# A change to a kernel

A Trainium2 kernel in raw Bass. Each change is traced through the code before it is run; then its result is given, and at the end why.

## The kernel

This version passes the check below. Parts that the changes do not touch are left out, as marked.

~~~python
import math
from contextlib import ExitStack
import concourse.bass as bass
from concourse import mybir
P = 128
ALU = mybir.AluOpType
ACT = mybir.ActivationFunctionType
AX = mybir.AxisListType
F32 = mybir.dt.float32
BF16 = mybir.dt.bfloat16
U8 = mybir.dt.uint8
I32 = mybir.dt.int32
LN_EPS = 1e-5
NORM_EPS = 1e-12
# ... lines 15 to 19 left out
def gnn_stack(nc, x_d, adj_d, Qw, Qb, Kw, Kb, Vw, Vb, a_rel, Pw, Pb, w_k, w_q, W2, a2, out_d):
    N, D = x_d.shape
    NT = N // P
    H = a_rel.shape[2]
    DM = Qw.shape[1]
    DC = DM // P
    REL = 2
    E = w_k.shape[1]
    HALF = 512
    TW = 2 * HALF
    NB = N // TW
    PARTS = 3
    DA = D + 1
    DX = D + 2
    RING = 16
    BLOCKS = N // HALF
    PER_HEAD = BLOCKS * NT
    SLOTS = 6
    TRIO = 3
    MAIN, DEN = 6, 7
    BLKS = 4
    NINE = PARTS * PARTS
    STAGED = 16
    TB = HALF // P
    HB = NT // 2
# ... lines 45 to 48 left out
    with ctx:
        def sb(name, shape, dt=F32):
            return ctx.enter_context(nc.sbuf_tensor(name, shape, dt))
        big = sb("big", [P, NT * N])
        mask = sb("mask", [P, NT, N], U8)
        x = sb("x_nat", [P, NT, D])
        h = sb("h_nat", [P, NT, DX])
        hT = sb("hT", [P, N])
        work = sb("work", [P, NT, D])
# ... lines 58 to 64 stand in the diff
        op_r = sb("op_r", [P, 2, N], BF16)
        wall = sb("wall", [DA, NQ])
        arel = sb("arel", [P, REL, 2 * DC, H])
        pb = sb("pb", [P, D])
        wkq = sb("wkq", [P, 2 * E])
        w2 = sb("w2", [D, D])
        w2T = sb("w2T", [D, D])
        a12 = sb("a12", [D, 2])
        w2c = sb("w2c", [D, DX])
# ... lines 74 to 80 left out
        vrow = part(2 * N).rearrange("p (b n) -> p b n", b=2)
# ... lines 82 to 88 left out
        tab2 = part(3 * NT).rearrange("p (q t) -> p q t", t=NT)
# ... lines 90 to 93 left out
        SW = 32
# ... lines 95 to 97 left out
        accT = outT[:, 0, :]
        blk = outT[:, 1, :].rearrange("p (b n) -> p b n", b=BLKS)
# ... lines 100 to 110 left out
        out2T = outT[:, 0, :]
        vrow2 = outT[:, 2, :]
        half2 = outT[:, 1, :].rearrange("p (c n) -> p c n", c=BLOCKS)
        W2R = 8
        at[0] = H // 2 * N
        w2ring = part(W2R * N).rearrange("p (r n) -> p r n", r=W2R)
# ... lines 117 to 124 left out
        def home(t):
            return t if t < FIRST else FIRST + (t - FIRST) % ROUND
# ... lines 127 to 132 stand in the diff
        qT, kT = op_l[:, 0, :], op_r[:, 0, :]
        y = sb("y_nat", [P, NT, D])
        wflat = work[:, :, :].rearrange("p t d -> p (t d)")
# ... lines 136 to 143 stand in the diff
        v2 = y[:, :, :]
        den_t = y[:, :, :].rearrange("p t d -> p (t d)").rearrange("p (b n) -> p b n", b=2)
# ... lines 146 to 148 left out
        lhs3 = part(N)
        rden = part(N)
        rdis = part(N)
# ... lines 152 to 162 left out
        ps = ctx.enter_context(nc.psum_tensor("ps", [P, 8, HALF], F32))
# ... lines 164 to 168 left out
        names = """x_in w_in a_in l12_in staged0 staged1 vrow_in0 vrow_in1 vrow2 rows_out out_done ids ids2
            ones dve_chain adj_turned adj_copied ln_var ln_std h_ready h_turned hT_ready
# ... lines 171 to 177 stand in the diff
            mirrored sums z_turned th_in th h3_ready h2_ready beta_ready s2_scaled v_ready h_dot coef_ready
            h_scaled g_turned g_read g_read_b""".split()
# ... lines 180 to 184 left out
        def bc(v, n=D):
            return v.unsqueeze(2).to_broadcast([P, NT, n])
        TILES0 = H * PER_HEAD
        BY_ROW = H * BLOCKS - 2
        UNITS = TILES0 // 4 * 3
        LATER = [("adj", n) for n in range(2 * FIRST, 2 * NT)] + [("value", t) for t in range(NT)]
        ORDER = []
# ... lines 192 to 195 left out
        VISITS = -(-len(ORDER) // TRIO)
# ... lines 197 to 279 left out
        for jt in range(1, NT):
# ... lines 281 to 308 left out
        def _(pool):
# ... lines 310 to 327 left out
            pool.wait_ge(s["h_turned"], 1)
# ... lines 329 to 332 left out
            def normalise(n):
                i0 = n % BLOCKS * HALF
                pool.wait_ge(s["main_free"], n + 1)
                pool.wait_ge(rrow_in[n % 2], 16 * (n // 2 + 1))
                dst = accT[:, i0:i0 + HALF] if n < BLOCKS else blk[:, n % BLKS, :]
                pool.tensor_tensor(dst, blk[:, n % BLKS, :], rrow[:, n % 2, :], ALU.mult).then_inc(s["normed"], 1)
# ... lines 339 to 342 left out
            for k in range(TILES0):
# ... lines 344 to 352 left out
                if k % PER_HEAD == 40 and head + 1 < H:
                    if head + 1 == EARLY:
                        pool.wait_ge(s["vals_read"], NT)
# ... lines 356 to 370 stand in the diff
                    pool.wait_ge(s["logs"], 2 * k + 2)
                    pool.tensor_tensor(wB[:, u, :], wB[:, u, :], wA[:, u, :], ALU.subtract).then_inc(s["ratio"], 1)
                if k >= 1:
                    u = (k - 1) % NW
                    pool.wait_ge(s["l2"], k)
                    pool.tensor_tensor(wD[:, u, :], wD[:, u, :], wC[:, u, :], ALU.subtract).then_inc(s["art"], 1)
            hf = h[:, :, 0:D]
            pool.wait_ge(s["beta_ready"], 1)
            pool.tensor_tensor(y[:, :, :], z[:, :, 0:D], bc(stat[:, 0, :]), ALU.mult).then_inc(s["s2_scaled"], 1)
            pool.wait_ge(s["v_ready"], 1)
            pool.tensor_tensor(work[:, :, :], hf, y[:, :, :], ALU.mult).then_inc(s["h_dot"], 1)
            pool.wait_ge(s["coef_ready"], 1)
            pool.tensor_tensor(work[:, :, :], hf, bc(stat[:, 4, :]), ALU.mult).then_inc(s["h_scaled"], 1)
        @block.vector
        def _(dve):
            chain = [0]
            def link(ins):
                chain[0] += 1
                ins.then_inc(s["dve_chain"], 1)
                dve.wait_ge(s["dve_chain"], chain[0])
            def ts(out, in_, s1, s2, o0, o1=None):
                if o1 is None:
                    return dve.tensor_scalar(out, in_, s1, None, o0)
                return dve.tensor_scalar(out, in_, s1, s2, o0, o1)
            def tt(out, a, b, op):
                return dve.tensor_tensor(out, a, b, op)
            roots = [0]
            def root(dst, var, of=slice(0, NT)):
                ts(stat[:, 4, of], var, 1.0, None, ALU.mult).then_inc(s["ln_var"], 1)
# ... lines 400 to 449 left out
            dve.tensor_copy(wall[:, :], ps[0:DA, 7, 0:NQ]).then_inc(s["wall_ready"], 1)
# ... lines 451 to 491 left out
            for dst, src in ((wide_l, slot_l), (wide_r, slot_r)):
                dve.tensor_copy(dst, src.unsqueeze(2).to_broadcast([P, NT, P // SW, SW])).then_inc(s["slots_built"], 1)
# ... lines 494 to 498 left out
            def select(k):
# ... lines 500 to 502 left out
                if k < PER_HEAD and k % NT == 0:
                    dve.wait_ge(s["adj_copied"], 2 * TB * (k // NT + 1))
                dve.copy_predicated(ring[:, k % RING, :], mask[:, jt, i0:i0 + HALF], ps[:, slot("tile", k), :])\
                    .then_inc(s["selected"], 1)
            def reciprocal_row(n):
# ... lines 508 to 510 left out
                dve.reciprocal(rden0[:, b, :], rden0[:, 2 + b, :]).then_inc(s["rden_ready"], 1)
            def add_block(n):
                i0 = n % BLOCKS * HALF
                dve.wait_ge(s["normed"], n + 1)
                if n >= 2 * BLOCKS:
                    dve.wait_ge(s["added"], n - 2 * BLOCKS + 1)
                dve.tensor_tensor(accT[:, i0:i0 + HALF], accT[:, i0:i0 + HALF], blk[:, n % BLKS, :], ALU.add)\
# ... lines 518 to 524 stand in the diff
                    reciprocal_row(k // NT - 1)
                if k % NT == 12 and BLOCKS <= k // NT - 2 < BY_ROW:
                    add_block(k // NT - 2)
                if k == TILES0 // 2:
                    dve.wait_ge(s["l12_in"], 16 * 7)
# ... lines 530 to 575 stand in the diff
                q_part = kq_part[:, c, :].rearrange("p (t e) -> p t e", t=NT)[:, :, E:2 * E]
                dve.tensor_copy(q_slot[:, :, n * E:(n + 1) * E], q_part)
                r = dve.tensor_copy(q_slot[:, :, P // 2 + n * E:P // 2 + (n + 1) * E], q_part)
            r.then_inc(s["q_slots"], 1)
            link(tt(kq_rem, kq, kq, ALU.mult))
            link(dve.reduce_sum(stat[:, 0:2, :].rearrange("p a t -> p (a t)"), kq_rem.rearrange("p (m e) -> p m e", e=E), AX.X))
            dve.reduce_max(small[:, 0:2], stat[:, 0:2, :].rearrange("p a t -> p (a t)").rearrange("p (t w) -> p w t", w=2),
                           AX.X).then_inc(s["mx_done"], 1)
            dve.wait_ge(s["big_ready"], 1)
            link(dve.reduce_max(small[0:1, 2:4], ps[0:1, 6, 0:2 * P].rearrange("p (w n) -> p w n", w=2), AX.X))
            tt(small[0:1, 4:5], small[0:1, 2:3], small[0:1, 3:4], ALU.mult).then_inc(s["big_b"], 1)
            dve.wait_ge(s["kq_t"], 1)
            dve.tensor_copy(qT[0:E2, :].rearrange("p (b n) -> p b n", b=2), psb[0:E2, 0:2, :]).then_inc(s["kq_ready"], 1)
            dve.wait_ge(s["kq_t"], 2)
            dve.tensor_copy(kT[0:E2, 0:TW], psb[0:E2, 2, :]).then_inc(s["kq_ready"], 1)
            dve.wait_ge(s["big_s"], 1)
            ts(small[:, 6:7], ps[:, 6, 2 * P:2 * P + 1], -1.0, None, ALU.mult).then_inc(s["big_bias"], 1)
            for k in range(n1):
# ... lines 594 to 596 left out
                tt(e, e, mask[:, jt, b * TW:(b + 1) * TW], ALU.mult).then_inc(s["e_masked"], 1)
            def take_y(n, c):
                dve.wait_ge(s["y_turned"], n * BLOCKS + c + 1)
                v = ps[:, c, :].rearrange("p (t d) -> p t d", d=P)
                of = slice(c * TB, (c + 1) * TB)
                per_row = stat[:, 3, of]
                link(dve.reduce_sum(work[:, of, :], v.rearrange("p t (w d) -> p t d w", w=2), AX.X))
                if n == 0:
                    link(dve.reciprocal(per_row, work[:, of, D - 1]))
                    link(tt(Y[0][:, of, 1:D], work[:, of, 0:D - 1], per_row.unsqueeze(2).to_broadcast([P, TB, D - 1]),
                            ALU.mult))
                    link(dve.reduce_sum(stat[:, 2, of], Y[0][:, of, 1:D], AX.X))
                    ts(Y[0][:, of, 0:1].rearrange("p t o -> p (t o)"), stat[:, 2, of], -1.0, None, ALU.mult)\
                        .then_inc(s["y_ready"], 1)
# ... lines 611 to 616 stand in the diff
                if n < 2:
                    dve.wait_ge(s["y_ready"], (n + 1) * BLOCKS)
                    link(dve.scalar_tensor_tensor(x[:, :, :], Y[n], (1.0, 0.5)[n], x[:, :, :], ALU.mult, ALU.add))
            for c in range(BLOCKS):
                of = slice(c * TB, (c + 1) * TB)
# ... lines 622 to 628 left out
            dve.reduce_max(small[:, 0:1], s2v[:, 1, :], AX.X).then_inc(s["mx_done"], 1)
            dve.wait_ge(s["mx_read"], 2)
            dve.reduce_max(small[0:1, 20:21], ps[0:1, 4, 3 * P:4 * P], AX.X).then_inc(s["mxrow"], 1)
            dve.wait_ge(s["mxb"], 2)
            link(dve.tensor_copy(small[:, 40:41], ps[:, 4, 3 * P - 1:3 * P]))
            link(ts(s2v[:, 1, :], s2v[:, 1, :], small[:, 40:41], None, ALU.subtract))
            ts(tab2[:, 1, :], s2v[:, 1, :], 1.0 - SLOPE, None, ALU.mult)
            ts(tab2[:, 2, :], s2v[:, 1, :], SLOPE, None, ALU.mult).then_inc(s["tab_in"], 1)
            dve.wait_ge(s["tab_ready"], 2)
# ... lines 638 to 660 stand in the diff
            dve.wait_ge(s["x2"], 2)
            link(dve.scalar_tensor_tensor(x[:, :, :], work[:, :, :], 1.0, x[:, :, :], ALU.subtract, ALU.add))
            layer_norm("h3_ready")
            dve.wait_ge(s["h3_ready"], 1)
            link(tt(work[:, :, :], h[:, :, 0:D], h[:, :, 0:D], ALU.mult))
            link(dve.reduce_sum(h[:, :, DA:DX].rearrange("p t o -> p (t o)"), work[:, :, :], AX.X))
            for v in range(2):
# ... lines 668 to 674 stand in the diff
            top2 = (1.0 - 1e-5) ** 2
            for k in range(n3 + LAG_M):
# ... lines 677 to 685 left out
                if k < n3:
# ... lines 687 to 690 left out
                    ts(wD[:, u, :], ps[:, 0, :], BALL_EPS, top2, ALU.max, ALU.mult).then_inc(s["den_c"], 1)
# ... lines 692 to 764 left out
        def _(act):
# ... lines 766 to 786 left out
            for kind, t in PROLOGUE:
# ... lines 788 to 800 left out
                elif kind == "tab":
# ... lines 802 to 804 left out
                    act.activation(mT[:, :], ps[:, 7, 0:P], ACT.Copy).then_inc(s["m_copied"], 1)
                elif kind == "slots":
# ... lines 807 to 811 left out
                    act.activation(splitT[:, 2 * HALF:], psb[:, 7, HALF:], ACT.Copy).then_inc(s["split_copied"], 1)
            def main_out(n):
                act.wait_ge(s["products"], (n + 1) * NT // 2)
                if n >= BLKS:
# ... lines 816 to 818 left out
                    else:
                        act.wait_ge(s["added"], m - BLOCKS + 1)
                act.activation(blk[:, n % BLKS, :], ps[:, MAIN, :], ACT.Copy).then_inc(s["main_free"], 1)
            def den_out(n):
                act.wait_ge(s["denned"], (n + 1) * NT // 4)
# ... lines 824 to 829 stand in the diff
                    if kind == "tile":
                        act.wait_ge(s["crossed"], k + 1)
                        act.activation(ps[:, at_slot, :], ps[:, at_slot, :], ACT.Relu, scale=-1.0).then_inc(s["relus"], 1)
                    elif kind == "adj":
                        adj_out(k, at_slot)
# ... lines 835 to 851 stand in the diff
            act.wait_ge(s["big_bias"], 1)
            for k in range(n1):
                (jt, b), p2 = TILES1[k], k % 2
                act.wait_ge(s["e_scores"], k + 1)
                act.activation(eT[:, jt, b * TW:(b + 1) * TW], ps[:, 2 * p2:2 * p2 + 2, :].rearrange("p b n -> p (b n)"),
                               ACT.Exp, bias=small[:, 6:7], scale=1.0 / math.sqrt(E)).then_inc(s["e_exp"], 1)
            def y_out(n, c):
# ... lines 859 to 862 left out
                act.activation(yT[:, c * HALF:(c + 1) * HALF], ps[:, 4 + c, :], ACT.Copy).then_inc(s["y_read"], 1)
            def hT_out(c):
                act.wait_ge(s["hc_turned"], c + 1)
                act.activation(hT[0:DA, c * HALF:(c + 1) * HALF], ps[0:DA, c, :], ACT.Copy).then_inc(s["hTc_ready"], 1)
# ... lines 867 to 878 left out
            act.activation(tab2[:, 1:3, :], tab2[:, 1:3, :], ACT.Exp).then_inc(s["tab_ready"], 1)
            for c in range(BLOCKS):
                act.wait_ge(s["row_bc"], c + 1)
                act.activation(ps[:, c, :], ps[:, c, :], ACT.Relu, bias=small[:, 40:41]).then_inc(s["relus"], 1)
# ... lines 883 to 894 stand in the diff
            act.preload_act_table_set("natural_log_exp_and_others")
# ... lines 896 to 902 stand in the diff
            for k in range(n3 + 2):
                if k < n3:
# ... lines 905 to 924 left out
            act.activation(yT[0:DX, TW:N], ps[0:DX, 6:8, :].rearrange("p b n -> p (b n)"), ACT.Copy).then_inc(s["y_read"], 1)
# ... lines 926 to 929 left out
        def _(pe):
# ... lines 931 to 937 left out
            def weights():
                pe.wait_ge(s["w_in"], 16 * 6)
                for n in range(3):
                    cols = wload[:, n, :].rearrange("k (p c) -> k c p", c=DC) if n < 2 else \
# ... lines 942 to 995 left out
            for kind, t in PROLOGUE:
# ... lines 997 to 1018 left out
                elif kind == "split":
# ... lines 1020 to 1022 left out
                    for c in range(nblk):
                        bank, o = (4, c * P) if c < 8 else (7, HALF + (c - 8) * P)
                        r = pe.transpose(psb[:, bank, o:o + P], flat[:, c * P:(c + 1) * P], identb[:, :])
                    r.then_inc(s["split_turned"], 1)
                else:
                    pe.wait_ge(s["adj_copied"], 2 * FIRST)
                    for bank in range(4):
                        pe.wait_ge(s["slots_built"], bank // 2 + 1)
                        for j in range(8):
                            src = (wide_l, wide_r)[bank // 2][:, bank % 2 * 8 + j, :, :].rearrange("p g r -> p (g r)")
# ... lines 1033 to 1063 left out
            def aggregate(u):
                head, n, jt = u // PER_HEAD, u // NT, u % NT
                pe.wait_ge(s["selected"], u + 2)
                if u % PER_HEAD == 0:
                    pe.wait_ge(s["v_scaled"], head + 1)
                if jt == 0 and n >= 1:
                    pe.wait_ge(s["main_free"], n)
# ... lines 1071 to 1074 left out
            def denominators(u):
                head, n, jt = u // PER_HEAD, u // NT, u % NT
                if jt == 0 and n >= 1:
                    pe.wait_ge(s["den_free"], n)
                for w in range(4):
# ... lines 1080 to 1085 stand in the diff
                    if kind == "tile":
                        raise_floor(k)
                for kind, k in trio(v):
                    if kind == "tile":
                        cross(k)
                    elif kind == "adj":
                        turn_adj(k, free_slot("adj", k))
# ... lines 1093 to 1132 stand in the diff
                r = pe.transpose(psb[0:E2, t // 8, t % 8 * P:(t % 8 + 1) * P], q_slot[:, t, :], identb[:, :])
            r.then_inc(s["kq_t"], 1)
# ... lines 1135 to 1137 left out
            r.then_inc(s["big_ready"], 1)
            pe.wait_ge(s["k_slots"], 2 * len(K_PART))
            for t in range(NT // 2):
                r = pe.transpose(psb[0:E2, 2, t * P:(t + 1) * P], k_slot[:, t, :], identb[:, :])
            r.then_inc(s["kq_t"], 1)
            pe.wait_ge(s["big_b"], 2)
            pe.matmul(ps[:, 6, 2 * P:2 * P + 1], onesf[0:1, :], small[0:1, 5:6], start=True, stop=True).then_inc(s["big_s"], 1)
            pe.wait_ge(s["kq_ready"], 2)
            for k in range(n1 + LAG_E):
                if k < n1:
# ... lines 1148 to 1150 left out
                    for w in range(2):
                        r0 = w * P // 2
                        m = pe.matmul(ps[:, 2 * p2 + w, :], qT[r0:r0 + ER, jt * P:(jt + 1) * P],
                                      kT[r0:r0 + ER, b * HALF:(b + 1) * HALF], start=True, stop=True)
                    m.then_inc(s["e_scores"], 1)
# ... lines 1156 to 1161 stand in the diff
                            jt = TILES1[mm - 1 + w // 2][0]
                            m = pe.matmul(ps[SW * w:SW * (w + 1), 4 + c, :], h[:, jt, 1 + SW * (w % 2):1 + SW * (w % 2 + 1)],
# ... lines 1164 to 1187 left out
            pe.wait_ge(s["wall_ready"], 2)
            for n in range(1, APPS):
                for c in range(BLOCKS):
                    pe.wait_ge(s["y_read"], (n - 1) * BLOCKS + c + 1)
                    for jp in range(NT // 2):
                        if c == 0:
                            for b in {1: {0: (0, 1), 2: (2,), 4: (3,)}}.get(n, {2: (3,)}).get(jp, ()):
                                turn_y(n - 1, b)
                            pe.wait_ge(s["y_ready"], (n - 1) * BLOCKS + jp * 2 // TB + 1)
# ... lines 1197 to 1217 left out
            pe.transpose(ps[0:1, 4, 3 * P:4 * P], small[:, 0:1], ident[:, :]).then_inc(s["mx_read"], 1)
            pe.wait_ge(s["mxrow"], 2)
# ... lines 1220 to 1252 stand in the diff
            pe.wait_ge(s["g_read"], 1)
            pe.wait_ge(s["g_read_b"], 1)
            turn(0, lambda t: g3[:, 1, t, :], DX, s["g_turned"])
            pe.wait_ge(s["g_read"], 3)
            pe.wait_ge(s["g_read_b"], 3)
            for k in range(n3 + LAG_S):
                if k < n3:
                    for bank, rhs, sem, read in ((0, rden, s["den"], s["den_c"]), (1, rdis, s["dis"], s["dis_c"])):
# ... lines 1261 to 1265 left out
                        r.then_inc(sem, 1)
# ... lines 1267 to 1310 left out
~~~

## The check

Each version is built for the chip and then run in the instruction-level simulator with its race detector on. The run must end, and the outputs must be finite and agree with the reference within bounds. A version can fail by a data race, a semaphore race, a deadlock, NaN or inf, wrong values, a read of memory that it has not written, or a refusal by the build. The simulator fills memory that was never written with NaN and refuses most reads of bytes that still belong to an earlier tile.

## Change 1, to the kernel above

~~~diff
--- before.py
+++ after.py
@@ -58,7 +58,7 @@
         ident = sb("ident", [P, P])
         identb = sb("identb", [P, P], BF16)
         onesf = sb("onesf", [P, P])
-        fold2 = sb("fold2", [P, D + 1])
+        fold2 = sb("fold2", [P, D + 2])
         stat = sb("stat", [P, 8, NT])
         small = sb("small", [P, 64])
         op_l = sb("op_l", [P, 2, N], BF16)
@@ -127,6 +127,11 @@
         def landed(t):
             return 16 * (1 if t < FIRST else (t - FIRST) // ROUND + 1)
         eT = big[:, :].rearrange("p (t n) -> p t n", t=NT)
+        spare = [vrow[:, n // 2, n % 2 * TW:(n % 2 + 1) * TW] for n in range(4)]
+        sq1, sq2, yr = [spare[n].rearrange("p (t d) -> p t d", t=NT) for n in range(3)]
+        cent = arel[0:D, :, :, :].rearrange("p r c h -> p (r c h)")
+        GROUPS = slice(0, NT - TB), slice(NT - TB, NT)
+        y_mean, y_prod = small[:, 24:24 + NT], small[:, 8:8 + NT]
         Q_PART, K_PART = (0, 0, 0, 1, 1, 2), (0, 1, 2, 0, 1, 0)
         ER = len(Q_PART) * E
         E2 = P // 2 + ER
@@ -136,8 +141,8 @@
         yflat = y[:, :, :].rearrange("p t d -> p (t d)")
         hT2 = hT[:, 0:N // 2]
         KQ = NT * 2 * E
-        kq, kq_rem = wflat[:, 0:KQ], wflat[:, KQ:2 * KQ]
-        kq_part = wflat[:, 2 * KQ:2 * KQ + 3 * KQ // 2].bitcast(BF16).rearrange("p (c n) -> p c n", c=PARTS)
+        kq, kq_rem = spare[3][:, 0:KQ], spare[3][:, KQ:2 * KQ]
+        kq_part = spare[3][:, 2 * KQ:2 * KQ + 3 * KQ // 2].bitcast(BF16).rearrange("p (c n) -> p c n", c=PARTS)
         q_slot = yflat[:, 0:NT * E2 // 2].bitcast(BF16).rearrange("p (t e) -> p t e", t=NT)
         k_slot = hT[:, N // 2:N // 2 + NT * E2 // 4].bitcast(BF16).rearrange("p (t e) -> p t e", t=NT // 2)
         yT = hT
@@ -171,7 +176,7 @@
             w_turned w_copied wa_done wall_ready s_done mx_done mx_read mxrow mxb tab_in tab_ready split_ready
             split_turned split_copied m_turned m_copied m_out vw_done vw_ready vp_done vp_read vals_done vals_read slots_built slots_turned slots_in v_scaled
             based crossed relus floored selected products denned main_free den_free den_dma den_in rden_ready rden_dma rrow_in0 rrow_in1 normed added
-            last_den last_rows acc_rows out_turned fold_ready x_ready q_slots k_slots kq_parts centered squared h_copied kq_ready kqn_done big_ready kq_t big_b big_s
+            last_den last_rows acc_rows out_turned fold_ready x_ready q_slots k_slots kq_parts relu_ready squared means scaled x_back wkq_ready cent_done h_copied kq_ready kqn_done big_ready kq_t big_b big_s
             big_bias e_scores e_exp e_masked e_products y_read y_turned y_ready y_products wh_done
             wh_ready s2_done hc_ready hc_turned hTc_ready row_bc gated products2 denned2 half2_out acc2_out den2_out den2_turned
             x2 den dis den_c dis_c logs ratio un l1 l2 art scl scl_e wgt wm3 turned3
@@ -356,15 +361,19 @@
                     scale_values(head + 1)
                 if k % NT == 14 and 0 <= k // NT - 2 < BY_ROW:
                     normalise(k // NT - 2)
-            pool.wait_ge(s["h_ready"], 2)
-            pool.tensor_copy(h[:, :, 0:D], work[:, :, :]).then_inc(s["h_copied"], 1)
+            pool.wait_ge(s["means"], 1)
+            pool.tensor_tensor(h[:, :, 0:D], yr, bc(y_mean), ALU.subtract).then_inc(s["h_copied"], 1)
             pool.memset(k_slot[:, :, ER:P // 2], 0.0)
+            pool.wait_ge(s["h_copied"], 1)
+            pool.wait_ge(s["scaled"], 1)
+            pool.tensor_tensor(h[:, :, 0:D], h[:, :, 0:D], bc(stat[:, 2, :]), ALU.mult).then_inc(s["h_copied"], 1)
             pool.wait_ge(s["kq_parts"], 1)
             k_part = kq_part.rearrange("p c (b w j e) -> p c w b j e", b=NB, w=2, e=2 * E)
             for w in range(2):
                 for n, c in enumerate(K_PART):
                     pool.tensor_copy(k_slot.rearrange("p (b j) e -> p b j e", b=NB)[:, :, :, w * P // 2 + n * E:w * P // 2 + (n + 1) * E],
                                      k_part[:, c, w, :, :, 0:E]).then_inc(s["k_slots"], 1)
+            pool.tensor_tensor(x[:, :, :], work[:, :, :], bc(stat[:, 7, :]), ALU.add).then_inc(s["x_back"], 1)
             for k in range(n3 + 1):
                 if k < n3:
                     u = k % NW
@@ -518,7 +527,11 @@
                     .then_inc(s["added"], 1)
             dve.wait_ge(s["ids2"], 2)
             link(tt(fold2[:, 0:D], ident[:, 0:D], ident[:, D:2 * D], ALU.add))
-            dve.reduce_sum(fold2[:, D:D + 1], ident[:, 0:P:32], AX.X).then_inc(s["fold_ready"], 1)
+            ts(fold2[:, 0:D], fold2[:, 0:D], -1.0 / D, None, ALU.add)
+            dve.memset(fold2[:, D:DA], 1.0 / D)
+            for w in range(2):
+                ts(cent[:, w * D:(w + 1) * D], ident[0:D, 0:D], -1.0 / D, None, ALU.add)
+            dve.reduce_sum(fold2[:, DA:DX], ident[:, 0:P:32], AX.X).then_inc(s["fold_ready"], 1)
             for k in range(TILES0):
                 select(k)
                 if k % NT == 15 and 0 <= k // NT - 1 < BY_ROW:
@@ -530,46 +543,68 @@
                     dve.wait_ge(s["adj_turned"], 2 * NT)
                     dve.memset(h[:, :, D:DA], 1.0)
                     link(tt(x[:, :, :], x[:, :, :], pb[:, :].unsqueeze(1).to_broadcast([P, NT, D]), ALU.add))
+                    link(dve.reduce_sum(stat[:, 0, :], x[:, :, :], AX.X))
+                    ts(stat[:, 7, :], stat[:, 0, :], 1.0 / D, None, ALU.mult)
+                    link(dve.scalar_tensor_tensor(work[:, :, :], bc(stat[:, 0, :]), -1.0 / D, x[:, :, :], ALU.mult, ALU.add))
+            acc = ps[:, 0:4, 0:TB * DA].rearrange("p b (t d) -> p b t d", d=DA)
+            dve.wait_ge(s["acc_rows"], 1)
+            link(tt(work.rearrange("p (b t) d -> p b t d", t=TB), work.rearrange("p (b t) d -> p b t d", t=TB), acc[:, :, :, 0:D],
+                    ALU.add))
+            mean = stat[:, 7, :].rearrange("p (b t) -> p b t", t=TB)
+            link(tt(mean, mean, acc[:, :, :, D], ALU.add))
+            dve.wait_ge(s["cent_done"], 1)
             dve.wait_ge(s["w_turned"], 2)
+            dve.tensor_copy(wkq[:, :], ps[:, 4, D:D + 2 * E]).then_inc(s["wkq_ready"], 1)
             dve.tensor_copy(w2T[:, :], ps[0:D, 4, 0:D]).then_inc(s["w_copied"], 1)
             dve.tensor_copy(w2c[:, 0:D], w2[:, :])
-            dve.wait_ge(s["last_den"], 1)
-            link(dve.reciprocal(small[:, 48:56], ps[:, 3, 0:8]))
-            dve.wait_ge(s["acc_rows"], 1)
-            link(tt(x[:, :, :], x[:, :, :], ps[:, 0:2, :].rearrange("p b (t d) -> p (b t) d", d=D), ALU.add))
-            dve.wait_ge(s["last_rows"], 1)
-            link(tt(work[:, 8:NT, :], ps[:, 2, :].rearrange("p (t d) -> p t d", d=D),
-                    small[:, 48:56].unsqueeze(2).to_broadcast([P, 8, D]), ALU.mult))
-            link(tt(x[:, 8:NT, :], x[:, 8:NT, :], work[:, 8:NT, :], ALU.add))
-            dve.wait_ge(s["wa_done"], 2)
-            dve.tensor_copy(w2c[:, D:DX], ps[0:D, 4, D:DX]).then_inc(s["wall_ready"], 1)
-            link(dve.reduce_sum(stat[:, 0, :], x[:, :, :], AX.X))
-            dve.scalar_tensor_tensor(work[:, :, :], bc(stat[:, 0, :]), -1.0 / D, x[:, :, :], ALU.mult, ALU.add)\
-                .then_inc(s["centered"], 1)
-            dve.wait_ge(s["centered"], 1)
-            link(ts(y[:, :, :], work[:, :, :], 0.0, None, ALU.max))
-            link(dve.reduce_sum(stat[:, 3, :], y[:, :, :], AX.X))
-            dve.wait_ge(s["squared"], 1)
-            dve.scalar_tensor_tensor(work[:, :, :], bc(stat[:, 3, :]), -1.0 / D, y[:, :, :], ALU.mult, ALU.add)\
-                .then_inc(s["centered"], 1)
-            link(dve.reduce_sum(stat[:, 1, :], h[:, :, 0:D], AX.X))
-            link(ts(stat[:, 1, :], stat[:, 1, :], NORM_EPS ** 2 / D, LN_EPS * NORM_EPS ** 2, ALU.mult, ALU.add))
+            def add_rows(n):
+                bank, t0 = 4 + n, NT - 2 * TB + n * TB
+                rden = small[:, 48 + n * TB:48 + (n + 1) * TB]
+                dve.wait_ge(s["last_den"], n + 1)
+                link(dve.reciprocal(rden, ps[:, 5 + 2 * n, 0:TB]))
+                dve.wait_ge(s["last_rows"], n + 1)
+                for t in range(t0, t0 + TB):
+                    j = t - t0
+                    r = dve.scalar_tensor_tensor(work[:, t, :], ps[:, bank, j * DA:j * DA + D], rden[:, j:j + 1], work[:, t, :],
+                                                 ALU.mult, ALU.add)
+                link(r)
+                of = GROUPS[n]
+                ts(yr[:, of, :], work[:, of, :], 0.0, None, ALU.max).then_inc(s["relu_ready"], 1)
+                rows = ps[:, bank, 0:TB * DA].rearrange("p (t d) -> p t d", d=DA)[:, :, D]
+                link(tt(rden, rden, rows, ALU.mult))
+                link(tt(stat[:, 7, t0:t0 + TB], stat[:, 7, t0:t0 + TB], rden, ALU.add))
+            add_rows(0)
+            of = GROUPS[0]
+            dve.wait_ge(s["relu_ready"], 1)
+            dve.reduce_sum(stat[:, 0, of], yr[:, of, :], AX.X)
             dve.wait_ge(s["squared"], 2)
-            link(dve.reduce_sum(stat[:, 3, :], y[:, :, :], AX.X))
+            dve.reduce_sum(stat[:, 1, of], sq1[:, of, :], AX.X)
+            dve.reduce_sum(stat[:, 3, of], sq2[:, of, :], AX.X)
+            add_rows(1)
+            of = GROUPS[1]
+            dve.wait_ge(s["relu_ready"], 2)
+            link(dve.reduce_sum(stat[:, 0, of], yr[:, of, :], AX.X))
+            ts(y_mean, stat[:, 0, :], 1.0 / D, None, ALU.mult).then_inc(s["means"], 1)
+            dve.wait_ge(s["means"], 1)
+            tt(y_prod, y_mean, stat[:, 0, :], ALU.mult)
+            dve.wait_ge(s["squared"], 4)
+            link(dve.reduce_sum(stat[:, 1, of], sq1[:, of, :], AX.X))
+            ts(stat[:, 1, :], stat[:, 1, :], NORM_EPS ** 2 / D, LN_EPS * NORM_EPS ** 2, ALU.mult, ALU.add)
+            link(dve.reduce_sum(stat[:, 3, of], sq2[:, of, :], AX.X))
+            link(tt(stat[:, 3, :], stat[:, 3, :], y_prod, ALU.subtract))
             link(tt(stat[:, 1, :], stat[:, 1, :], stat[:, 3, :], ALU.max))
             root(stat[:, 2, :], stat[:, 1, :])
-            tt(work[:, :, :], work[:, :, :], bc(stat[:, 2, :]), ALU.mult).then_inc(s["h_ready"], 1)
-            dve.wait_ge(s["h_turned"], 2)
-            dve.tensor_copy(hT2[:, 0:HALF], ps[:, 0, :]).then_inc(s["hT_ready"], 1)
-            dve.wait_ge(s["h_copied"], 1)
+            dve.memset(q_slot[:, :, ER:P // 2], 0.0).then_inc(s["scaled"], 1)
+            dve.wait_ge(s["wa_done"], 2)
+            dve.tensor_copy(w2c[:, D:DX], ps[0:D, 5, 5 * D:5 * D + 2]).then_inc(s["wall_ready"], 1)
             dve.wait_ge(s["kqn_done"], 1)
-            link(dve.tensor_copy(kq.rearrange("p (u w e) -> p w u e", w=2, e=2 * E),
-                                 ps[:, 4:6, 0:KQ // 2].rearrange("p w (u e) -> p w u e", e=2 * E)))
+            link(tt(kq.rearrange("p (u w e) -> p w u e", w=2, e=2 * E),
+                    ps[:, 6:8, 0:KQ // 2].rearrange("p w (u e) -> p w u e", e=2 * E),
+                    stat[:, 2, :].rearrange("p (u w) -> p w u", w=2).unsqueeze(3).to_broadcast([P, 2, NT // 2, 2 * E]), ALU.mult))
             link(dve.tensor_copy(kq_part[:, 0, :], kq))
             link(tt(kq_rem, kq, kq_part[:, 0, :], ALU.subtract))
             link(dve.tensor_copy(kq_part[:, 1, :], kq_rem))
             link(tt(kq_rem, kq_rem, kq_part[:, 1, :], ALU.subtract))
-            dve.memset(q_slot[:, :, ER:P // 2], 0.0)
             dve.tensor_copy(kq_part[:, 2, :], kq_rem).then_inc(s["kq_parts"], 1)
             dve.wait_ge(s["kq_parts"], 1)
             for n, c in enumerate(Q_PART):
@@ -611,6 +646,7 @@
                 else:
                     tt(Y[n][:, of, :], work[:, of, :], per_row.unsqueeze(2).to_broadcast([P, TB, D]), ALU.mult)\
                         .then_inc(s["y_ready"], 1)
+            dve.wait_ge(s["x_back"], 1)
             for n in range(APPS - 1):
                 for c in range(BLOCKS):
                     take_y(n, c)
@@ -638,23 +674,27 @@
             tt(v2.rearrange("p (b t) d -> p b t d", b=BLOCKS), wh[:, :, :, 0:D],
                tab2[:, 2, :].rearrange("p (b t) -> p b t", b=BLOCKS).unsqueeze(3).to_broadcast([P, BLOCKS, TB, D]), ALU.mult)\
                 .then_inc(s["wh_ready"], 1)
-            for jt in range(NT):
-                for b in range(NB):
-                    if jt == 0:
-                        dve.wait_ge(s["vrow2"], 2 * b + 2)
+            def join_halves(c):
+                dve.wait_ge(s["half2_out"], c + 1)
+                dve.tensor_tensor(out2T[0:D, c * HALF:(c + 1) * HALF], ps[0:D, c, :], half2[0:D, c, :], ALU.add)\
+                    .then_inc(s["acc2_out"], 1)
+            for b in range(NB):
+                dve.wait_ge(s["vrow2"], 2 * b + 2)
+                for jt in range(NT):
                     if jt >= W2R:
-                        dve.wait_ge(s["denned2"], (jt - W2R) // 4 * BLOCKS + 2 * b + 2)
+                        dve.wait_ge(s["denned2"], b * NT // 2 + (jt - W2R) // 4 * 2 + 2)
+                    if b == 1 and jt == 6:
+                        join_halves(0)
+                        join_halves(1)
                     dve.scalar_tensor_tensor(w2ring[:, jt % W2R, b * TW:(b + 1) * TW], vrow2[:, b * TW:(b + 1) * TW],
                                              tab2[:, 1, jt:jt + 1], mask[:, jt, b * TW:(b + 1) * TW], ALU.max, ALU.mult)\
                         .then_inc(s["gated"], 1)
-            for c in range(BLOCKS):
-                dve.wait_ge(s["half2_out"], c + 1)
-                dve.tensor_tensor(out2T[0:D, c * HALF:(c + 1) * HALF], ps[0:D, c, :], half2[0:D, c, :], ALU.add)\
-                    .then_inc(s["acc2_out"], 1)
-            dve.wait_ge(s["den2_turned"], 1)
+            join_halves(2)
+            join_halves(3)
+            dve.wait_ge(s["den2_turned"], 2)
             link(dve.reduce_sum(stat[:, 2, :], ps[:, 4:8, :].rearrange("p b (t w r) -> p (b t) w r", w=4, r=32)[:, :, :, 0], AX.X))
             link(dve.reciprocal(stat[:, 3, :], stat[:, 2, :]))
-            dve.wait_ge(s["out_turned"], 1)
+            dve.wait_ge(s["out_turned"], 2)
             link(tt(y[:, :, :], ps[:, 0:2, :].rearrange("p b (t d) -> p (b t) d", d=D), bc(stat[:, 3, :]), ALU.mult))
             ts(work[:, :, :], y[:, :, :], 0.0, None, ALU.min).then_inc(s["x2"], 1)
             link(dve.scalar_tensor_tensor(x[:, :, :], y[:, :, :], 0.0, x[:, :, :], ALU.max, ALU.add))
@@ -668,7 +708,7 @@
                 dve.memset(g3[:, v, :, D + v:D + v + 1], 1.0)
                 r = dve.tensor_copy(g3[:, v, :, D + 1 - v:D + 2 - v], h[:, :, DA:DX])
             r.then_inc(s["h_ready"], 1)
-            for dst, bank, sem, n in ((lhs3, 0, s["h_turned"], 3), (rden, 4, s["g_turned"], 1), (rdis, 0, s["g_turned"], 2)):
+            for dst, bank, sem, n in ((lhs3, 0, s["h_turned"], 4), (rden, 4, s["g_turned"], 1), (rdis, 0, s["g_turned"], 2)):
                 dve.wait_ge(sem, n)
                 dve.tensor_copy(dst[0:DX, 0:TW], ps[0:DX, bank:bank + 2, :].rearrange("p b n -> p (b n)"))\
                     .then_inc(s["g_read"], 1)
@@ -824,6 +864,14 @@
                 if n >= 2:
                     act.wait_ge(s["den_dma"], 16 * (n - 1))
                 act.activation(den_t[:, n % 2, :], ps[:, DEN, :], ACT.Copy).then_inc(s["den_free"], 1)
+            def square(dst, src, n):
+                act.wait_ge(s["relu_ready"], n + 1)
+                act.activation(dst[:, GROUPS[n], :], src[:, GROUPS[n], :], ACT.Square).then_inc(s["squared"], 1)
+            def turned_out(bank, cols, n):
+                act.wait_ge(s["h_turned"], n + 2)
+                o = bank * HALF - n * HALF // 2 + cols.start
+                act.activation(hT2[:, o:o + cols.stop - cols.start], ps[:, bank, cols], ACT.Copy)\
+                    .then_inc(s["hT_ready"], 1)
             for v in range(LAST):
                 for kind, k in trio(v):
                     at_slot = slot(kind, k)
@@ -835,17 +883,20 @@
                     else:
                         values_out(k)
                 for u in range(units(v), units(v + 1)):
-                    if u % 12 == 10:
+                    last = u >= UNITS - 3
+                    if u % 12 == (11 if last else 10):
                         main_out(u // 12)
-                    if u % 12 == 11:
+                    if u % 12 == (10 if last else 11):
                         den_out(u // 12)
-            act.wait_ge(s["centered"], 1)
-            act.activation(h[:, :, 0:D], work[:, :, :], ACT.Square).then_inc(s["squared"], 1)
-            act.wait_ge(s["centered"], 2)
-            act.activation(y[:, :, :], work[:, :, :], ACT.Square).then_inc(s["squared"], 1)
+                        if last:
+                            square(sq1, work, 0)
+            square(sq2, yr, 0)
+            turned_out(0, slice(0, HALF), 0)
+            turned_out(1, slice(0, HALF // 2), 0)
+            turned_out(2, slice(0, HALF // 2), 1)
+            square(sq1, work, 1)
+            square(sq2, yr, 1)
             root(2)
-            act.wait_ge(s["h_turned"], 2)
-            act.activation(hT2[:, HALF:2 * HALF], ps[:, 1, :], ACT.Copy).then_inc(s["hT_ready"], 1)
             act.wait_ge(s["big_b"], 1)
             act.activation(small[0:1, 5:6], small[0:1, 4:5], ACT.Sqrt, scale=1.0 / E).then_inc(s["big_b"], 1)
             act.preload_act_table_set("natural_log_exp_and_others")
@@ -883,12 +934,13 @@
                 act.wait_ge(s["relus"], TILES0 + c + 1)
                 act.activation(vrow2[:, c * HALF:(c + 1) * HALF], ps[:, c, :], ACT.Exp, scale=SLOPE - 1.0)\
                     .then_inc(s["vrow2"], 1)
-            for c in range(BLOCKS):
-                act.wait_ge(s["products2"], (NT // 2 - 1) * BLOCKS + c + 1)
-                act.activation(half2[0:D, c, :], ps[D:2 * D, c, :], ACT.Copy).then_inc(s["half2_out"], 1)
-            for c in range(BLOCKS):
-                act.wait_ge(s["denned2"], (NT // 4 - 1) * BLOCKS + c + 1)
-                act.activation(hT[:, c * HALF:(c + 1) * HALF], ps[:, 4 + c, :], ACT.Copy).then_inc(s["den2_out"], 1)
+            for b in range(NB):
+                for c in (2 * b, 2 * b + 1):
+                    act.wait_ge(s["products2"], b * NT + NT - 2 + c % 2 + 1)
+                    act.activation(half2[0:D, c, :], ps[D:2 * D, c, :], ACT.Copy).then_inc(s["half2_out"], 1)
+                for c in (2 * b, 2 * b + 1):
+                    act.wait_ge(s["denned2"], b * NT // 2 + NT // 2 - 2 + c % 2 + 1)
+                    act.activation(hT[:, c * HALF:(c + 1) * HALF], ps[:, 4 + c, :], ACT.Copy).then_inc(s["den2_out"], 1)
             act.wait_ge(s["x2"], 1)
             act.activation(work[:, :, :], work[:, :, :], ACT.Exp).then_inc(s["x2"], 1)
             root(7)
@@ -896,7 +948,7 @@
             act.wait_ge(s["h3_ready"], 1)
             for v in range(2):
                 act.activation(g3[:, v, :, 0:D], h[:, :, 0:D], ACT.Copy, scale=-2.0).then_inc(s["h2_ready"], 1)
-            for dst, bank, sem, n in ((lhs3, 2, s["h_turned"], 3), (rden, 6, s["g_turned"], 1), (rdis, 2, s["g_turned"], 2)):
+            for dst, bank, sem, n in ((lhs3, 2, s["h_turned"], 4), (rden, 6, s["g_turned"], 1), (rdis, 2, s["g_turned"], 2)):
                 act.wait_ge(sem, n)
                 act.activation(dst[0:DX, TW:N], ps[0:DX, bank:bank + 2, :].rearrange("p b n -> p (b n)"), ACT.Copy)\
                     .then_inc(s["g_read_b"], 1)
@@ -1080,6 +1132,38 @@
                     m = pe.matmul(ps[32 * w:32 * (w + 1), DEN, :], q0[:, head, jt + w:jt + w + 1].to_broadcast([P, 32]),
                                   ring[:, (u + w) % RING, :], start=(jt == 0), stop=(jt == NT - 4))
                 m.then_inc(s["denned"], 1)
+            PAIRS = [range(g.start // 2, g.stop // 2) for g in GROUPS]
+            def earlier_heads():
+                pe.wait_ge(s["selected"], TILES0 - 2)
+                pe.wait_ge(s["fold_ready"], 1)
+                pe.wait_ge(s["added"], BY_ROW - BLOCKS)
+                for t in range(NT):
+                    m = pe.matmul(ps[:, t // TB, t % TB * DA:(t % TB + 1) * DA], accT[:, t * P:(t + 1) * P], fold2[:, 0:DA],
+                                  start=True, stop=True)
+                m.then_inc(s["acc_rows"], 1)
+                pe.wait_ge(s["selected"], TILES0 - 1)
+                pe.wait_ge(s["l12_in"], 16 * 7)
+                pe.matmul(ps[:, 4, D:D + 2 * E], cent[:, :], wkq[0:D, :], start=True, stop=True).then_inc(s["cent_done"], 1)
+                pe.transpose(ps[0:D, 4, 0:D], w2[:, :], ident[0:D, 0:D]).then_inc(s["w_turned"], 1)
+            def fold_den(n):
+                pe.wait_ge(s["den_free"], BY_ROW + n + 1)
+                for j in range(TB):
+                    m = pe.matmul(ps[:, 5 + 2 * n, j:j + 1], den_t[:, (BY_ROW + n) % 2, j * P:(j + 1) * P],
+                                  fold2[:, DA:DX], start=True, stop=True)
+                m.then_inc(s["last_den"], 1)
+            def fold_rows(n):
+                pe.wait_ge(s["main_free"], BY_ROW + n + 1)
+                for j in range(TB):
+                    m = pe.matmul(ps[:, 4 + n, j * DA:(j + 1) * DA], blk[:, (BY_ROW + n) % BLKS, j * P:(j + 1) * P],
+                                  fold2[:, 0:DA], start=True, stop=True)
+                m.then_inc(s["last_rows"], 1)
+            def turn_pairs(n):
+                pe.wait_ge(s["relu_ready"], n + 1)
+                for u in PAIRS[n]:
+                    o = u % TB * P - n * HALF // 2
+                    r = pe.transpose(ps[:, u // TB + n, o:o + P], yr.rearrange("p t d -> p (t d)")[:, u * P:(u + 1) * P],
+                                     ident[:, :])
+                r.then_inc(s["h_turned"], 1)
             pe.wait_ge(s["vp_read"], BLOCKS)
             for v in range(LAST):
                 for kind, k in trio(v - 1):
@@ -1093,40 +1177,32 @@
                     else:
                         values(k)
                 for u in range(units(v), units(v + 1)):
+                    if u >= UNITS - 3:
+                        u = UNITS - 3 + (u - UNITS + 5) % 3
                     if u % 3 < 2:
                         aggregate(4 * (u // 3) + 2 * (u % 3))
                     else:
                         denominators(4 * (u // 3))
-            pe.wait_ge(s["selected"], TILES0)
-            pe.wait_ge(s["fold_ready"], 1)
-            pe.wait_ge(s["l12_in"], 16 * 7)
-            pe.transpose(ps[0:D, 4, 0:D], w2[:, :], ident[0:D, 0:D]).then_inc(s["w_turned"], 1)
-            pe.wait_ge(s["added"], BY_ROW - BLOCKS)
-            for t in range(NT):
-                m = pe.matmul(ps[:, t // 8, t % 8 * D:(t % 8 + 1) * D], accT[:, t * P:(t + 1) * P], fold2[:, 0:D],
-                              start=True, stop=True)
-            m.then_inc(s["acc_rows"], 1)
-            pe.wait_ge(s["den_free"], BY_ROW + 2)
-            for c in range(8):
-                m = pe.matmul(ps[:, 3, c:c + 1], den_t[:, c // 4, c % 4 * P:(c % 4 + 1) * P], fold2[:, D:D + 1],
-                              start=True, stop=True)
-            m.then_inc(s["last_den"], 1)
-            pe.wait_ge(s["main_free"], BY_ROW + 2)
-            for c in range(8):
-                m = pe.matmul(ps[:, 2, c * D:(c + 1) * D], blk[:, (BY_ROW + c // 4) % BLKS, c % 4 * P:(c % 4 + 1) * P],
-                              fold2[:, 0:D], start=True, stop=True)
-            m.then_inc(s["last_rows"], 1)
-            pe.wait_ge(s["w_copied"], 4)
-            pe.matmul(ps[0:D, 4, D:DX], w2T[:, :], a12[:, :], start=True, stop=True).then_inc(s["wa_done"], 1)
-            pe.wait_ge(s["h_ready"], 2)
-            for u in range(NT // 2):
-                r = pe.transpose(ps[:, u // TB, u % TB * P:(u % TB + 1) * P], wflat[:, u * P:(u + 1) * P], ident[:, :])
-            r.then_inc(s["h_turned"], 1)
-            pe.wait_ge(s["hT_ready"], 4)
-            for u in range(NT // 2):
-                for w in range(2):
-                    m = pe.matmul(ps[:, 4 + w, u * 2 * E:(u + 1) * 2 * E], hT2[w * D:(w + 1) * D, u * P:(u + 1) * P],
-                                  wkq[w * D:(w + 1) * D, :], start=True, stop=True)
+                if v == VISITS:
+                    earlier_heads()
+                elif v == VISITS + 1:
+                    pe.wait_ge(s["selected"], TILES0)
+                    fold_den(0)
+                    pe.wait_ge(s["w_copied"], 4)
+                    pe.wait_ge(s["wkq_ready"], 1)
+                    fold_rows(0)
+            turn_pairs(0)
+            fold_den(1)
+            pe.matmul(ps[0:D, 5, 5 * D:5 * D + 2], w2T[:, :], a12[:, :], start=True, stop=True).then_inc(s["wa_done"], 1)
+            fold_rows(1)
+            turn_pairs(1)
+            pe.wait_ge(s["wkq_ready"], 1)
+            for n in range(2):
+                pe.wait_ge(s["hT_ready"], 4 + n)
+                for u in PAIRS[n]:
+                    for w in range(2):
+                        m = pe.matmul(ps[:, 6 + w, u * 2 * E:(u + 1) * 2 * E], hT2[w * D:(w + 1) * D, u * P:(u + 1) * P],
+                                      wkq[w * D:(w + 1) * D, :], start=True, stop=True)
             m.then_inc(s["kqn_done"], 1)
             pe.wait_ge(s["q_slots"], 1)
             for t in range(NT):
@@ -1156,6 +1232,8 @@
                 mm = k - LAG_E
                 if mm >= 1 and mm % 2:
                     pe.wait_ge(s["e_masked"], mm + 1)
+                    if mm == 1:
+                        pe.wait_ge(s["h_copied"], 2)
                     b = TILES1[mm][1]
                     for c in (2 * b, 2 * b + 1):
                         for w in range(4):
@@ -1220,33 +1298,38 @@
             pe.matmul(ps[:, 4, 3 * P - 1:3 * P], onesf[0:1, :], small[0:1, 20:21], start=True, stop=True).then_inc(s["mxb"], 1)
             row_scores(2)
             row_scores(3)
+            def turn_out(b):
+                pe.wait_ge(s["den2_out"], 2 * b + 2)
+                for t in range(b * HB, (b + 1) * HB):
+                    r = pe.transpose(ps[:, 4 + t // 4, t % 4 * P:(t % 4 + 1) * P], hT[:, t * P:(t + 1) * P], ident[:, :])
+                r.then_inc(s["den2_turned"], 1)
+                pe.wait_ge(s["acc2_out"], 2 * b + 2)
+                for t in range(b * HB, (b + 1) * HB):
+                    r = pe.transpose(ps[:, t // 8, t % 8 * D:(t % 8 + 1) * D], out2T[0:D, t * P:(t + 1) * P], ident[0:D, 0:D])
+                r.then_inc(s["out_turned"], 1)
             pe.wait_ge(s["wh_ready"], 1)
-            for jp in range(NT // 2):
-                for c in range(BLOCKS):
-                    pe.wait_ge(s["gated"], 4 * jp + 2 + c // 2 + 1)
-                    for w in range(4):
-                        jt = 2 * jp + w // 2
-                        m = pe.matmul(ps[SW * w:SW * (w + 1), c, :], v2[:, jt, SW * (w % 2):SW * (w % 2 + 1)],
-                                      w2ring[:, jt % W2R, c * HALF:(c + 1) * HALF],
-                                      start=(jp == 0), stop=(jp == NT // 2 - 1))
-                    m.then_inc(s["products2"], 1)
-                if jp % 2:
-                    for c in range(BLOCKS):
+            for b in range(NB):
+                for jp in range(NT // 2):
+                    pe.wait_ge(s["gated"], b * NT + 2 * jp + 2)
+                    for c in (2 * b, 2 * b + 1):
                         for w in range(4):
-                            jt = 2 * jp - 2 + w
-                            m = pe.matmul(ps[32 * w:32 * (w + 1), 4 + c, :], tab2[:, 2, jt:jt + 1].to_broadcast([P, 32]),
+                            jt = 2 * jp + w // 2
+                            m = pe.matmul(ps[SW * w:SW * (w + 1), c, :], v2[:, jt, SW * (w % 2):SW * (w % 2 + 1)],
                                           w2ring[:, jt % W2R, c * HALF:(c + 1) * HALF],
-                                          start=(jp == 1), stop=(jp == NT // 2 - 1))
-                        m.then_inc(s["denned2"], 1)
-            pe.wait_ge(s["den2_out"], BLOCKS)
-            for t in range(NT):
-                r = pe.transpose(ps[:, 4 + t // 4, t % 4 * P:(t % 4 + 1) * P], hT[:, t * P:(t + 1) * P], ident[:, :])
-            r.then_inc(s["den2_turned"], 1)
-            pe.wait_ge(s["acc2_out"], BLOCKS)
-            for t in range(NT):
-                r = pe.transpose(ps[:, t // 8, t % 8 * D:(t % 8 + 1) * D], out2T[0:D, t * P:(t + 1) * P], ident[0:D, 0:D])
-            r.then_inc(s["out_turned"], 1)
-            pe.wait_ge(s["h_ready"], 3)
+                                          start=(jp == 0), stop=(jp == NT // 2 - 1))
+                        m.then_inc(s["products2"], 1)
+                    if jp % 2:
+                        for c in (2 * b, 2 * b + 1):
+                            for w in range(4):
+                                jt = 2 * jp - 2 + w
+                                m = pe.matmul(ps[32 * w:32 * (w + 1), 4 + c, :], tab2[:, 2, jt:jt + 1].to_broadcast([P, 32]),
+                                              w2ring[:, jt % W2R, c * HALF:(c + 1) * HALF],
+                                              start=(jp == 1), stop=(jp == NT // 2 - 1))
+                            m.then_inc(s["denned2"], 1)
+                    if b == 1 and jp == 4:
+                        turn_out(0)
+            turn_out(1)
+            pe.wait_ge(s["h_ready"], 2)
             pe.wait_ge(s["h2_ready"], 2)
             turn(0, lambda t: h[:, t, :], DX, s["h_turned"])
             turn(4, lambda t: g3[:, 0, t, :], DX, s["g_turned"])
~~~

### Trace

1. Hunks in order.
- fold2 grows to D+2 columns.
- New views `spare`, `sq1`, `sq2`, `yr` over vrow, `cent` over arel, `y_mean`/`y_prod` over small.
- kq, kq_rem and kq_part move from work to `spare[3]`.
- Names: centered goes; relu_ready, means, scaled, x_back, wkq_ready, cent_done come.
- Pool builds h from yr in two steps and later rebuilds x.
- DVE prepares fold2 and cent, centres x into work at `TILES0 // 2`, and ends the head loop with `add_rows`.
- ACT squares in two groups and swaps the last main_out/den_out.
- PE folds earlier heads during the last visits, reorders the last three units, and moves kqn to banks 6 and 7.
- The second layer runs column half b outermost (gated, denned2, products2, turn_out).
- h_turned target becomes 4, h_ready target 2.

2. Shapes. The code uses N=2048, D=64, NT=16, TB=4, BLOCKS=4 consistently; a spare piece is TW=1024 = NT*D floats. fold2 columns are 0:64 fold, 64 the mean column, 65 the old 32-stride sum. `ps[:, 0:4, 0:TB * DA]` takes 260 of 512 columns. cent must have 128 columns: 2 * 2*DC * H = 128 if DM = H*D with H=8, DC=4. H is not printed, but a matmul with output `ps[:, 4, ...]` fits that. arel is last needed for wall, which DVE copied before it writes cent.

3. Does the algebra survive? fold2 minus 1/D yields aggregated rows minus their mean, and column D yields that mean. work starts as x minus mean, so it ends centred; stat row 7 gathers the mean. `x = work + stat7` restores x. stat3 = sum(y²) - y_mean*sum(y) is D times the variance, as the old centred square sum. kq uses centred weights times stat2 on uncentred yr: equal to the old product. Nothing differs beyond rounding.

4. DVE same-engine reads. The Trainium skill's VectorE page says the drain does not make read-after-write safe without a semaphore. `link(tt(fold2...))` precedes the in-place ts; stat0 is linked before both readers; `link(r)` closes the four work rows before the relu; relu_ready is waited on before reduce_sum. `ts(stat[:, 7, :], ...)` has no increment, but later linked instructions complete on the FIFO queue before the next use. y_mean is waited through means; y_prod is followed by links before the subtraction. Closed.

5. Head-loop end on PSUM. earlier_heads writes banks 0-3 after `selected >= TILES0 - 2`, bank 4 after TILES0-1, bank 5 after TILES0. That fits if the last two tiles sit in banks 4 and 5; slot() is left out. `added >= BY_ROW - BLOCKS` = 26 is met: add_block(29) follows select(508), before the 510th selection completes.

6. Reordered units. For u = UNITS-3, -2, -1, `(u - UNITS + 5) % 3` gives 2, 0, 1: denominators first, then both aggregates. Does denominators(508) read ring slots before select(511)? It has no selected wait of its own, and the preceding aggregate(506) waits only for 508. The wait that can cover it is `pe.wait_ge(s["selected"], TILES0)` at v == VISITS+1, placed after that visit's units. If the last three units lie in later visits the read is covered. units() and LAST are left out, so the printed lines neither close nor open it; the placement of that wait fits the covered case.

7. Deadlock around the tail. PE at VISITS+1 needs den_free 31 and main_free 31, which are ACT's den_out(30) and main_out(30), before the last units. Then fold_rows(0), DVE add_rows(0), relu_ready 1. ACT: den_out(31), square(sq1, g0) on relu_ready 1, main_out(31), square(sq2, g0). DVE waits squared 2 before add_rows(1); PE needs only relu_ready 1 for turn_pairs(0) and has already issued the last units. fold_den(1) needs den_free 32, fold_rows(1) main_free 32: both are met by ACT before it waits h_turned. No cycle.

8. Bank conflicts there. Bank 4: fold_rows(0) waits w_copied 4 and wkq_ready; DVE's later read of its column D meets no PE write, since PE goes to banks 0, 1, 7, 5, 2, 6, 7. Bank 5: reciprocal is done before relu_ready 1, after which PE writes it; DVE reads it again after last_rows 2, issued after wa. Bank 7: fold_den(1) waits for ACT's den_out(31), and kqn follows turn_pairs(1), which waited relu_ready 2, after DVE's reciprocal. The skill's PSUM page makes two engines in one bank × quadrant an error; each pair here has a semaphore.

9. Turned pairs. GROUPS are 0:12 and 12:16, so pairs 0-5 and 6-7. Pairs 0-3 go to bank 0, 4-5 to bank 1 columns 0 and 128, 6-7 to bank 2 columns 0 and 128. turned_out writes hT2 at 0, 512 and 2*512-256 = 768. hT_ready goes from 2 to 5; PE waits 4 and 5. h_turned goes 1, 2, 3, then 4. h_ready loses one increment and its last wait drops to 2.

10. Buffers in big. sq1/sq2 are vrow row 0, yr and kq row 1. By head parity the last head would use row 1, and yr is written after all selects, sq1 after relu_ready. eT overwrites them later: e_exp depends on kq_t 2, thus on k_slots, thus on Pool after it read yr and kq_part. den_t shares y with q_slot; the memset follows last_den 2. Closed on the printed order.

11. h, x, stat2. Pool's multiply on h waits h_copied 1 and scaled 1, the latter after root filled stat2. PE reads h after `h_copied >= 2`. Every wait is present.

12. Second layer. Per b: 16 gated, 16 products2, 8 denned2. PE waits b*16+2jp+2, covering jt = 2jp+1. DVE at jt=8, b=1 waits 8+2 = 10, quartet 0 of both columns. half2 waits 15, 16, 31, 32; den2_out 7, 8, 15, 16. join_halves(0) at b=1, jt=6 depends only on b=0 products. turn_out(0) after jp=4 needs den2_out 2 and acc2_out 2, then writes banks 4, 5 and 0, already read; turn_out(1) writes 6, 7 and 1. out2T and half2 are outT rows 0 and 1, apart from vrow2 in row 2. No cycle and no overlap seen.

13. Build. STT reads one PSUM tensor and small as scalar; tt of kq reads PSUM and SBUF. Pool touches only SBUF. `work.rearrange` is called on a tensor handle, a form the language allows. Growth is 4 bytes.

14. Forecast: a pass. The riskiest access is denominators(508) reading the last ring slots, closed by the selected TILES0 wait if the last units fall after VISITS+1; the unseen units() and slot() hold the remaining risk, which would show as a data race.

Verdict before the run: it passes the check (chance of passing: 75 in 100).

### Result

The version passed the check. It also gave the right result on a Trainium2 chip.

## Why change 1 passed

A near version failed with a data race:

~~~text
PsumBankConflict: PSUM bank conflict (core 0): DVE READ(ps) and the earlier PE WRITE(ps) both use PSUM bank 4, partitions 0-31, and nothing orders them: the earlier instruction is PE instruction #2961 and engine DVE is only synchronized with PE instructions through #2960.
Prior Instruction I-10743 :  PE Matmult out=[dt.float32@ps_set+2048:[[4096, 64], [1, 64]]] in=[dt.float32@ident_set:[[128, 64], [1, 64]], dt.float32@w2_set:[[64, 64], [1, 64]]] start_tensor_calc=True stop_tensor_calc=True is_transpose=True tile_size=(64, 64) tile_position=(0, 0)  update:S[w_turned]++1
[cut]
~~~

From that version to this one:

~~~diff
--- before.py
+++ after.py
@@ -554,6 +554,6 @@
             link(tt(mean, mean, acc[:, :, :, D], ALU.add))
             dve.wait_ge(s["cent_done"], 1)
+            dve.wait_ge(s["w_turned"], 2)
             dve.tensor_copy(wkq[:, :], ps[:, 4, D:D + 2 * E]).then_inc(s["wkq_ready"], 1)
-            dve.wait_ge(s["w_turned"], 2)
             dve.tensor_copy(w2T[:, :], ps[0:D, 4, 0:D]).then_inc(s["w_copied"], 1)
             dve.tensor_copy(w2c[:, 0:D], w2[:, :])
@@ -884,11 +884,11 @@
                         values_out(k)
                 for u in range(units(v), units(v + 1)):
-                    if u % 12 == (11 if u == UNITS - 1 else 10):
+                    last = u >= UNITS - 3
+                    if u % 12 == (11 if last else 10):
                         main_out(u // 12)
-                    if u == UNITS - 2:
+                    if u % 12 == (10 if last else 11):
                         den_out(u // 12)
-                        square(sq1, work, 0)
-                    elif u % 12 == 11 and u < UNITS - 1:
-                        den_out(u // 12)
+                        if last:
+                            square(sq1, work, 0)
             square(sq2, yr, 0)
             turned_out(0, slice(0, HALF), 0)
@@ -1161,5 +1161,6 @@
                 pe.wait_ge(s["relu_ready"], n + 1)
                 for u in PAIRS[n]:
-                    r = pe.transpose(ps[:, u // TB, u % TB * P:(u % TB + 1) * P], yr.rearrange("p t d -> p (t d)")[:, u * P:(u + 1) * P],
+                    o = u % TB * P - n * HALF // 2
+                    r = pe.transpose(ps[:, u // TB + n, o:o + P], yr.rearrange("p t d -> p (t d)")[:, u * P:(u + 1) * P],
                                      ident[:, :])
                 r.then_inc(s["h_turned"], 1)
~~~

The near version broke in PSUM bank 4, at the end of `earlier_heads()`. PE issues two writes there in a row: the `cent` matmul into `ps[:, 4, D:D + 2 * E]`, which increments `cent_done`, then the w2 transpose into `ps[0:D, 4, 0:D]`, which increments `w_turned`. DVE's first read copies only the matmul's columns into `wkq`.

The near version waited for `cent_done` alone before that copy, so the transpose could still be writing the same bank. The message names the transpose, I-10743, as the unordered PE write; the DVE read is not printed by name. DVE was synchronized through #2960, one PE instruction before the transpose, which is the `cent` matmul, and the only DVE read of bank 4 between the `cent_done` and `w_turned` waits is this copy. The other lines that differ change ACT's last units and the bank of `turn_pairs`; they touch neither bank 4 nor DVE's waits. Disjoint columns do not help: the Trainium skill's PSUM page makes the hazard one of bank and quadrant.

In this version `dve.wait_ge(s["w_turned"], 2)` precedes both copies. The next PE write to bank 4, in `fold_rows(0)`, waits for `w_copied` 4 and `wkq_ready` 1. The version passed in the simulator and gave the right result on the chip.

The trace in hindsight. The forecast was right. One detail is wrong without bearing on the verdict: step 5 lets `earlier_heads` write bank 5, but it writes only banks 0 to 4, and the bank 5 write after TILES0 is `fold_den(0)`'s. Step 8 decided most of it, but for bank 4 it closed only the writes from `fold_rows(0)` onward. It never paired the `wkq` copy with the w2 transpose, so the deciding `w_turned` wait went unmentioned. Step 14 named denominators(508) as the riskiest access instead.

Step 2 inferred H, step 5 rested on `slot()`, step 6 on `units()`, and step 10 on head parity. The pass settles for the simulator that those left-out lines raised no fault.

To carry over. When PE issues two writes to one PSUM bank and quadrant with separate semaphores, and the later write does not itself wait for another engine's first read there, check that this read waits for the later write too, even where the columns differ.
